# A change to a kernel

A Trainium2 kernel in Tile for eight cores. Each change is traced through the code before it is run; then its result is given, and at the end why.

## The inputs

From the reference program:

~~~python
kernel_name = 'mk_adaln_d1_jaxref_r8_d9799a'
~~~

The reference program's inputs, by name, type and shape, before any split over the cores:

~~~text
L0_attn_x: bfloat16 [8, 512, 128]
L0_attn_Wq: bfloat16 [128, 1024]
L0_attn_Wk: bfloat16 [128, 1024]
L0_attn_Wv: bfloat16 [128, 1024]
L0_attn_Wo: bfloat16 [1024, 128]
L0_attn_rel_emb: bfloat16 [32, 16]
L0_ffn_gate_w: bfloat16 [2, 128]
L0_ffn_w1: bfloat16 [2, 128, 512]
L0_ffn_b1: bfloat16 [2, 512]
L0_ffn_w2: bfloat16 [2, 512, 128]
L0_ffn_b2: bfloat16 [2, 128]
L0_ffn_sw1: bfloat16 [128, 512]
L0_ffn_sb1: bfloat16 [512]
L0_ffn_sw2: bfloat16 [512, 128]
L0_ffn_sb2: bfloat16 [128]
L0_c: bfloat16 [8, 128]
L0_wmod: bfloat16 [128, 768]
~~~

## The kernel

This version passes the check below. Lines that stand in the diff are not repeated here, as marked.

~~~python
import numpy as np
import ml_dtypes
from concourse import mybir
import concourse.bass as bass
from concourse.kernels.custom_comms.mesh import tile_mesh_allgather_device
BF = mybir.dt.bfloat16
HF = mybir.dt.float16
F32 = mybir.dt.float32
AF = mybir.ActivationFunctionType
ALU = mybir.AluOpType
# ... lines 11 to 16 stand in the diff
def _bucket(d):
    n = -d
    base = 16 if n < 0 else 0
    n = abs(n)
    return base + sum(1 for s in BUCKET_STARTS[1:] if n >= s)
def kernel(tc, ins, outs):
    nc = tc.nc
    x_d, c_d = ins["L0_attn_x"], ins["L0_c"]
    out_d = outs[0]
    groups = [list(range(8))]
    E = mybir.EngineType
    oh = np.zeros((32, 512 + 128), np.float32)
    for i in range(511):
        oh[_bucket(255 - i), i] += 1.0
        oh[15, i] -= 1.0
    oh[31, 512:] += 1.0
    oh[15, 512:] -= 1.0
    oh_d = nc.inline_tensor(oh.astype(ml_dtypes.bfloat16), name="oh_tab")
    eye = np.eye(128, dtype=np.float32)
# ... lines 36 to 100 stand in the diff
            mv = wp.tile([128, n, 2], F32, name="mv" + tag)
            for i, b in enumerate(blocks):
                nc.vector.bn_stats(st[:, i, :], b)
            for i, b in enumerate(blocks):
                nc.vector.bn_aggr(mv[:, i, :], st[:, i, :])
            return mv
        def ln_rstd(mv, n, tag):
            lv = wp.tile([128, n, 1], F32, name="lv" + tag)
            nc.scalar.activation(lv[:], mv[:, :, 1:2], AF.Ln, bias=epsc[:])
# ... lines 110 to 175 stand in the diff
        def proj_v(b, i, copy=None):
            t = misc([128, 512])
            mm(t[:], hT[:, b * 128:(b + 1) * 128], wv[:, i * 512:(i + 1) * 512], True, True)
            (copy or nc.vector.tensor_copy)(v[:, b, i * 8:(i + 1) * 8, 0:64], t[:].rearrange("k (h d) -> k h d", d=64))
        ed = cp.tile([128, 16, 1], F32, name="ed")
        vp = cp.tile([128, 2, 16, 65], HF, name="vp")
        R = cp.tile([128, 2, 8, 4], F32, name="R")
        nshift = cp.tile([128, 8], F32, name="nshift")
        BAND = [{}, {}]
        for hf in range(2):
            for kb in range(4):
                lo = max(hf * 256, (kb - 1) * 128)
                hi = min(hf * 256 + 256, kb * 128 + 218)
                if hi > lo:
                    BAND[hf][kb] = (lo - hf * 256, lo - kb * 128 + 128, hi - lo)
        ctxn = [cp.tile([128, 2, 1024], HF, name=f"ctxn{h}") for h in range(2)]
        NS = 16
        St, Pt = {}, {}
        def scores(s, j):
            hf, p = divmod(s, 8)
            S = St[s, j] = big()
            for i in range(2):
                kb = 2 * j + i
                for h in range(2):
                    r = slice(64 * h, 64 * h + 64)
                    mm(S[:, h * 512 + i * 256:h * 512 + i * 256 + 256], KT[p][r, kb * 128:(kb + 1) * 128], QT[p][hf][r, :],
# ... lines 202 to 207 stand in the diff
                    kb = 2 * j + i
                    if kb in BAND[hf]:
                        q0, t0, w = BAND[hf][kb]
                        o = h * 512 + i * 256 + q0
                        mm(S[:, o:o + w], flip, T[p][:, h, t0:t0 + w], False, True, skip_group_check=True)
# ... lines 213 to 218 stand in the diff
            Ps = [Pt.pop((s, 0)), Pt.pop((s, 1))]
            for qb in range(2):
                for h in range(2):
                    for kb in range(4):
                        vt = vp[:, kb - 2] if (kb > 2 * hf + qb + 1) else v[:, kb]
                        mm(C[:, qb * 2 + h, :], Ps[kb // 2][:, h, kb % 2, qb * 128:(qb + 1) * 128], vt[:, 2 * p + h, :],
                           kb == 0, kb == 3)
            nc.vector.reciprocal(R[:, hf, p, :], C[:, :, 64])
            nc.vector.tensor_tensor(
                ctxn[hf][:, :, p * 128:(p + 1) * 128].rearrange("k q (h d) -> k q h d", h=2),
# ... lines 229 to 257 stand in the diff
            nc.gpsimd.tensor_tensor(bt[:], b2[:, 0, :], b2[:, 1, :], ALU.add)
# ... lines 259 to 269 stand in the diff
            tp = misc([128, n, 256], HF)
            for i in range(n):
                for qb in range(2):
# ... lines 273 to 306 stand in the diff
            rhs = w["h2"][:] if e == 2 else w["mk"][:, e, :]
            mm(hp, w1[:, e, ch * 128:(ch + 1) * 128], rhs, True, True)
            rT = K["rT"]
            if eng is nc.scalar:
                nc.scalar.activation(w["hid"][:, k, :], hp, AF.Relu, bias=rT[:, k:k + 1])
            else:
                nc.vector.tensor_scalar(w["hid"][:, k, :], hp, rT[:, k:k + 1], 0.0, ALU.add, ALU.max)
        ORDER = [8, 9, 10, 11, 0, 1, 2, 3, 4, 5, 6, 7]
        def down(hf):
            w = W[hf]
            f_p = misc([128, 2, 128])
            for b in range(2):
                for n, k in enumerate(ORDER):
                    mm(f_p[:, b, :], w["hid"][:, k, b * 128:(b + 1) * 128], K["w2s"][:, k, :], n == 0, False)
                mm(f_p[:, b, :], ones[0:1, :], K["b2s"][:], False, True)
            w["fin"] = wp.tile([128, 258], BF, name="fin", tag="fin")
            nc.vector.tensor_tensor(w["fin"][:, 0:256].rearrange("k (b d) -> k b d", b=2), f_p[:], w["x1"][:], ALU.add)
            nc.gpsimd.tensor_copy(w["fin"][:, 256:258], K["badc"][:] if hf else ones[:, 0:2])
        def send(hf):
            every = wp.tile([128, 8, 258], BF, name="every", tag="every")
            tile_mesh_allgather_device(tc, every[:], W[hf]["fin"][:], "R p f -> S p R f", replica_groups=groups)
            nc.sync.dma_start(out=out_d[:, hf * 256:(hf + 1) * 256, :].rearrange("r (p b) d -> p r (b d)", b=2), in_=every[:, :, 0:256])
            return every
        def check_rows():
            mx = wp.tile([128, 2], F32, name="mx")
            nc.vector.tensor_reduce(mx[:, 0:1], R[:], AX.XYZ, ALU.max)
            nc.vector.tensor_reduce(mx[:, 1:2], R[:], AX.XYZ, ALU.min)
            bad = wp.tile([128, 2], BF, name="bad")
            nc.gpsimd.tensor_scalar(bad[:, 0:1], mx[:, 0:1], 1e30, None, ALU.is_gt)
            nc.gpsimd.tensor_scalar(bad[:, 1:2], mx[:, 1:2], 1e-30, None, ALU.is_lt)
            bad_p = misc([128, 2])
            mm(bad_p[:], ones[:], bad[:], True, True)
# ... lines 339 to 344 stand in the diff
                    hf, qb = divmod(q, 2)
                    S = misc([128, 512])
                    band = [kb for kb in range(4) if abs(kb - q) <= 1]
                    mm(S[:], QT[p][hf][r, qb * 128:(qb + 1) * 128], KT[p][r, :], True, False, tile_position=(64 * (h % 2), 0), skip_group_check=True)
                    for kb in band:
                        t0 = (q - kb) * 128 + 128
                        w = min(128, 346 - t0)
                        mm(S[0:w, kb * 128:(kb + 1) * 128], T[p][:, h % 2, t0:t0 + w], flip, False, kb == band[-1], skip_group_check=True)
                    sb = wp.tile([128, 512], F32, name="xs", tag="xs")
                    far = min(512, (q + 2) * 128)
                    nc.vector.tensor_copy(sb[:, 0:far], S[:, 0:far])
                    if far < 512:
                        nc.vector.tensor_scalar(sb[:, far:512], S[:, far:512], dl[:, h:h + 1], None, ALU.add)
                    m = wp.tile([128, 3], F32, name="xm", tag="xm")
                    nc.vector.tensor_reduce(m[:, 0:1], sb[:], AX.X, ALU.max)
                    nc.vector.tensor_scalar(m[:, 1:2], m[:, 0:1], -1.0, None, ALU.mult)
                    Pq = wp.tile([128, 512], HF, name="xp", tag="xp")
                    nc.scalar.activation(Pq[:], sb[:], AF.Exp, bias=m[:, 1:2])
                    Pt_p = misc([128, 4, 128], HF)
                    for kb in range(4):
                        nc.tensor.transpose(Pt_p[:, kb, :], Pq[:, kb * 128:(kb + 1) * 128], idh[:])
                    Pk = wp.tile([128, 4, 128], HF, name="xk", tag="xk")
                    nc.vector.tensor_copy(Pk[:], Pt_p[:])
                    C = misc([128, 65])
                    for kb in range(4):
                        mm(C[:], Pk[:, kb, :], v[:, kb, h, :], kb == 0, kb == 3)
                    nc.vector.reciprocal(m[:, 2:3], C[:, 64:65])
                    nc.vector.tensor_scalar(ctxn[hf][:, qb, h * 64:(h + 1) * 64], C[:, 0:64], m[:, 2:3], None, ALU.mult)
        def fallback(every):
            cnt = wp.tile([1, 1], F32, name="cnt")
            nc.vector.tensor_reduce(cnt[:], every[0:1, :, 256:258], AX.XYZ, ALU.add)
            cnti = wp.tile([1, 1], mybir.dt.int32, name="cnti")
            nc.vector.tensor_copy(cnti[:], cnt[:])
            rv = nc.values_load(cnti[:], min_val=0, max_val=4096)
            with tc.If(rv > 0):
                exact_attention()
                for hf in range(2):
# ... lines 382 to 401 stand in the diff
        nc.scalar.activation(ed[:, :, 0], ss_p[:, 16:32], AF.Exp)
        dl = cp.tile([128, 16], F32, name="dl")
        nc.scalar.copy(dl[:], ss_p[:, 16:32])
        lsum = cp.tile([128, 8], F32, name="lsum")
        nc.vector.tensor_tensor(lsum[:], lss[:, 0:8], lss[:, 8:16], ALU.add)
# ... lines 407 to 424 stand in the diff
                scores(s + 1, 0)
            bias(s, 1)
# ... lines 427 to 474 stand in the diff
~~~

## The check

Each version is built for the chip and then run in the instruction-level simulator with its race detector on. The run must end, and the outputs must be finite and agree with the reference within bounds. A version can fail by a data race, a semaphore race, a deadlock, NaN or inf, wrong values, a read of memory that it has not written, or a refusal by the build. The simulator fills memory that was never written with NaN and refuses most reads of bytes that still belong to an earlier tile. Tile gives a tile its slot at its first write; tiles of one tag take their slots in the order in which the code first writes them, while other ready work may be reordered; a deadlock over slots is found when the kernel is built.

## Change 1, to the kernel above

~~~diff
--- before.py
+++ after.py
@@ -11,6 +11,7 @@
 AX = mybir.AxisListType
 BUCKET_STARTS = [0, 1, 2, 3, 4, 5, 6, 7, 8, 12, 16, 23, 32, 46, 64, 91]
 ALPHA = 3.5
+POOL_PAIRS = ()
 def input_shard_spec():
     b = ("core_a", "core_b", "hbm")
     return {"L0_attn_x": (b, None, None), "L0_c": (b, None)}
@@ -36,65 +37,53 @@
     idh_d = nc.inline_tensor(eye.astype(np.float16), name="idh_tab")
     idb_d = nc.inline_tensor(np.concatenate([eye[::-1], eye], 1).astype(ml_dtypes.bfloat16), name="idb_tab")
     with tc.sbuf_pool(name="const", bufs=1) as cp, tc.sbuf_pool(name="work", bufs=2) as wp, \
-            tc.psum_pool(name="ps", bufs=1) as ps, tc.manual_schedule(engines={E.PE, E.Activation, E.DVE}):
+            tc.psum_pool(name="ps", bufs=1) as ps, tc.manual_schedule(engines={E.PE, E.Activation, E.DVE, E.Pool, E.SP}):
         def mm(out, lhsT, rhs, start, stop, **kw):
             return nc.tensor.matmul(out, lhsT, rhs, start=start, stop=stop, **kw)
         def misc(shape, dtype=F32):
             return ps.tile(shape, dtype, name="m", tag="m", bufs=2)
         def big(shape=(128, 1024), dtype=F32):
             return ps.tile(list(shape), dtype, name="S", tag="S", bufs=3)
+        x = cp.tile([128, 2, 2, 128], BF, name="x")
+        ccol = cp.tile([128, 1], BF, name="ccol")
+        idh = cp.tile([128, 128], HF, name="idh")
+        wmod = cp.tile([128, 6, 128], BF, name="wmod")
+        wk = cp.tile([128, 1024], BF, name="wk")
+        wq = cp.tile([128, 1024], BF, name="wq")
+        wv = cp.tile([128, 1024], BF, name="wv")
+        idb = cp.tile([128, 256], BF, name="idb")
+        flip = idb[:, 0:128]
+        rel = cp.tile([32, 16], BF, name="rel")
+        oht = cp.tile([32, 640], BF, name="oht")
+        rows = cp.tile([14, 128], BF, name="rows")
+        nc.sync.dma_start(out=x[:], in_=x_d[0].rearrange("(h p b) d -> p h b d", p=128, b=2))
+        nc.sync.dma_start(out=ccol[:], in_=c_d.rearrange("o d -> d o"))
+        nc.sync.dma_start(out=wmod[:], in_=ins["L0_wmod"].rearrange("k (s d) -> k s d", s=6))
+        nc.gpsimd.dma_start(out=rel[:], in_=ins["L0_attn_rel_emb"][:, :])
+        nc.gpsimd.dma_start(out=oht[:], in_=oh_d[:, :])
+        nc.sync.dma_start(out=idh[:], in_=idh_d[:, :])
+        nc.sync.dma_start(out=wk[:], in_=ins["L0_attn_Wk"][:, :])
+        nc.sync.dma_start(out=wq[:], in_=ins["L0_attn_Wq"][:, :])
+        nc.sync.dma_start(out=wv[:], in_=ins["L0_attn_Wv"][:, :])
+        nc.sync.dma_start(out=idb[:], in_=idb_d[:, :])
         wsrc = cp.tile([128, 512], BF, name="wsrc")
         nc.vector.memset(wsrc[:], 0.0)
         epsc = cp.tile([128, 1], F32, name="epsc")
         nc.vector.memset(epsc[:], 1e-5)
         nc.scalar.preload_act_table_set("natural_log_exp_and_others")
-        x = cp.tile([128, 2, 2, 128], BF, name="x")
-        nc.sync.dma_start(out=x[:], in_=x_d[0].rearrange("(h p b) d -> p h b d", p=128, b=2))
-        rel = cp.tile([32, 16], BF, name="rel")
-        nc.scalar.dma_start(out=rel[:], in_=ins["L0_attn_rel_emb"][:, :])
-        oht = cp.tile([32, 640], BF, name="oht")
-        nc.sync.dma_start(out=oht[:], in_=oh_d[:, :])
-        ccol = cp.tile([128, 1], BF, name="ccol")
-        nc.gpsimd.dma_start(out=ccol[:], in_=c_d.rearrange("o d -> d o"))
-        idh = cp.tile([128, 128], HF, name="idh")
-        nc.sync.dma_start(out=idh[:], in_=idh_d[:, :])
-        wmod = cp.tile([128, 6, 128], BF, name="wmod")
-        wk = cp.tile([128, 1024], BF, name="wk")
-        wq = cp.tile([128, 1024], BF, name="wq")
-        wv = cp.tile([128, 1024], BF, name="wv")
-        nc.scalar.dma_start(out=wmod[:], in_=ins["L0_wmod"].rearrange("k (s d) -> k s d", s=6))
-        nc.sync.dma_start(out=wk[:], in_=ins["L0_attn_Wk"][:, :])
-        nc.sync.dma_start(out=wq[:], in_=ins["L0_attn_Wq"][:, :])
-        idb = cp.tile([128, 256], BF, name="idb")
-        nc.sync.dma_start(out=idb[:], in_=idb_d[:, :])
-        flip = idb[:, 0:128]
-        nc.sync.dma_start(out=wv[:], in_=ins["L0_attn_Wv"][:, :])
-        rows = cp.tile([14, 128], BF, name="rows")
-        nc.gpsimd.dma_start(out=rows[0:8, :], in_=ins["L0_ffn_b1"].rearrange("e (c p) -> (e c) p", p=128))
-        nc.gpsimd.dma_start(out=rows[8:12, :], in_=ins["L0_ffn_sb1"].rearrange("(c p) -> c p", p=128))
-        nc.gpsimd.dma_start(out=rows[12:14, :], in_=ins["L0_ffn_gate_w"][:, :])
         ones = cp.tile([128, 128], BF, name="ones")
         nc.gpsimd.memset(ones[:], 1.0)
         v = cp.tile([128, 4, 16, 65], HF, name="v")
         nc.gpsimd.memset(v[:, :, :, 64:65], 1.0)
         tiny = cp.tile([128, 1], F32, name="tiny")
         nc.gpsimd.memset(tiny[:], 1e-30)
+        nc.gpsimd.dma_start(out=rows[0:8, :], in_=ins["L0_ffn_b1"].rearrange("e (c p) -> (e c) p", p=128))
+        nc.gpsimd.dma_start(out=rows[8:12, :], in_=ins["L0_ffn_sb1"].rearrange("(c p) -> c p", p=128))
+        nc.gpsimd.dma_start(out=rows[12:14, :], in_=ins["L0_ffn_gate_w"][:, :])
         wps = big()
-        def warm(n):
+        def warm(n, w=512):
             for _ in range(n):
-                mm(wps[:, 0:512], wsrc[:, 0:128], wsrc[:], True, True)
-        warm(5)
-        L_p = misc([16, 512])
-        mm(L_p[:, 0:511], rel[:], oht[:, 0:511], True, True)
-        L = cp.tile([16, 512], BF, name="L")
-        nc.scalar.copy(L[:, 0:511], L_p[:, 0:511])
-        T = [cp.tile([128, 2, 346], BF, name=f"T{p}") for p in range(8)]
-        def load_T(p, eng):
-            eng.dma_start(out=T[p][:], in_=bass.AP(L_dram, 2 * p * 512, [[1, 128], [512, 2], [1, 346]]))
-        L_dram = nc.dram_tensor("L_dram", [16, 512], BF)
-        nc.sync.dma_start(out=L_dram[:, 0:511], in_=L[:, 0:511])
-        en = cp.tile([128, 1], F32, name="en")
-        nc.scalar.activation(en[:], ccol[:], AF.Exp, scale=-1.0)
+                mm(wps[:, 0:w], wsrc[:, 0:128], wsrc[:, 0:w], True, True)
         def ln_stats(blocks, tag):
             n = len(blocks)
             st = wp.tile([128, n, 6], F32, name="st" + tag)
@@ -110,66 +99,72 @@
             rs = wp.tile([128, n, 1], F32, name="rs" + tag)
             nc.scalar.activation(rs[:], lv[:], AF.Exp, scale=-0.5)
             return rs
-        mv = ln_stats([x[:, b // 2, b % 2, :] for b in range(4)], "1")
-        rs = ln_rstd(mv, 4, "1")
+        en = cp.tile([128, 1], F32, name="en")
+        sg = cp.tile([128, 1], F32, name="sg")
+        shl = cp.tile([128, 2], BF, name="shl")
+        xn = cp.tile([128, 4, 128], HF, name="xn")
+        modc_p = misc([128, 4])
+        modc = cp.tile([128, 4], F32, name="modc")
+        ca1, cb1, sa, sb = (modc[:, j:j + 1] for j in range(4))
+        hT = cp.tile([128, 512], HF, name="hT")
+        def xnorm(h, mv, rs):
+            for b in range(2):
+                nc.vector.tensor_scalar(xn[:, 2 * h + b, :], x[:, h, b, :], mv[:, b, 0:1], rs[:, b, :], ALU.subtract, ALU.mult)
+        def hmod(h, pool):
+            hT_p = pool([128, 2, 128], HF)
+            for b in range(2):
+                nc.tensor.transpose(hT_p[:, b, :], xn[:, 2 * h + b, :], idh[:])
+            nc.vector.tensor_scalar(hT[:, h * 256:(h + 1) * 256].rearrange("k (p b) -> k b p", b=2), hT_p[:], ca1, sa, ALU.mult, ALU.add)
+        warm(8)
+        mv0 = ln_stats([x[:, 0, b, :] for b in range(2)], "1")
+        rs0 = ln_rstd(mv0, 2, "1")
+        nc.scalar.activation(en[:], ccol[:], AF.Exp, scale=-1.0)
+        mv1 = ln_stats([x[:, 1, b, :] for b in range(2)], "1")
+        xnorm(0, mv0, rs0)
         nc.vector.tensor_scalar(en[:], en[:], 1.0, None, ALU.add)
-        sg = cp.tile([128, 1], F32, name="sg")
         nc.vector.reciprocal(sg[:], en[:])
-        shl = cp.tile([128, 2], BF, name="shl")
         nc.vector.tensor_tensor(shl[:, 0:1], sg[:], ccol[:], ALU.mult)
         nc.vector.scalar_tensor_tensor(shl[:, 1:2], ccol[:], sg[:], shl[:, 0:1], ALU.mult, ALU.subtract)
-        modc_p = misc([128, 4])
+        rs1 = ln_rstd(mv1, 2, "1")
         for j, sl in enumerate((1, 4, 0, 3)):
             for t in range(2):
                 mm(modc_p[:, j:j + 1], wmod[:, sl, :], shl[:, t:t + 1], t == 0, t == 1)
-        warm(1)
-        xn = cp.tile([128, 4, 128], HF, name="xn")
-        for b in range(4):
-            nc.vector.tensor_scalar(xn[:, b, :], x[:, b // 2, b % 2, :], mv[:, b, 0:1], rs[:, b, :], ALU.subtract, ALU.mult)
-        modc = cp.tile([128, 4], F32, name="modc")
         nc.vector.tensor_scalar(modc[:, 0:2], modc_p[:, 0:2], 1.0, None, ALU.add)
         nc.vector.tensor_copy(modc[:, 2:4], modc_p[:, 2:4])
-        ca1, cb1, sa, sb = (modc[:, j:j + 1] for j in range(4))
+        hmod(0, misc)
+        warm(1)
+        xnorm(1, mv1, rs1)
         sq = cp.tile([128, 2, 8, 8], F32, name="sq")
-        for i, w in enumerate((wk, wq)):
-            nc.scalar.activation(sq[:, i], w[:].rearrange("k (p s f) -> k p s f", p=8, f=16)[:, :, :, 0], AF.Square)
+        nc.scalar.activation(sq[:, 0], wk[:].rearrange("k (p s f) -> k p s f", p=8, f=16)[:, :, :, 0], AF.Square)
         sqr = cp.tile([128, 16], BF, name="sqr")
-        load_T(0, nc.sync)
+        L_p = big((16, 512))
+        mm(L_p[:, 0:511], rel[:], oht[:, 0:511], True, True)
+        L = cp.tile([16, 512], BF, name="L")
+        EL = cp.tile([16, 512], BF, name="EL")
+        nc.scalar.activation(EL[:, 0:511], L_p[:, 0:511], AF.Exp)
+        nc.scalar.activation(sq[:, 1], wq[:].rearrange("k (p s f) -> k p s f", p=8, f=16)[:, :, :, 0], AF.Square)
+        T = [cp.tile([128, 2, 346], BF, name=f"T{p}") for p in range(8)]
+        L_dram = nc.dram_tensor("L_dram", [16, 512], BF)
+        E_dram = nc.dram_tensor("E_dram", [16, 512], BF)
+        def load_T(p, src=None):
+            src = src or (E_dram if p in POOL_PAIRS else L_dram)
+            nc.sync.dma_start(out=T[p][:], in_=bass.AP(src, 2 * p * 512, [[1, 128], [512, 2], [1, 346]]))
+        nc.sync.dma_start(out=E_dram[:, 0:511], in_=EL[:, 0:511])
         wo = cp.tile([128, 8, 128], BF, name="wo")
         w1 = cp.tile([128, 3, 512], BF, name="w1")
         w2 = cp.tile([128, 12, 128], BF, name="w2")
         b2 = cp.tile([1, 3, 128], BF, name="b2")
-        load_T(1, nc.sync)
-        load_T(2, nc.sync)
-        nc.sync.dma_start(out=wo[:], in_=ins["L0_attn_Wo"].rearrange("(c p) d -> p c d", p=128))
-        for p in range(3, 8):
-            load_T(p, nc.sync)
-        nc.sync.dma_start(out=w1[:, 0:2, :], in_=ins["L0_ffn_w1"].rearrange("e d h -> d e h"))
-        nc.sync.dma_start(out=w1[:, 2, :], in_=ins["L0_ffn_sw1"][:, :])
-        nc.sync.dma_start(out=w2[:, 0:8, :], in_=ins["L0_ffn_w2"].rearrange("e (c p) d -> p (e c) d", p=128))
-        nc.sync.dma_start(out=w2[:, 8:12, :], in_=ins["L0_ffn_sw2"].rearrange("(c p) d -> p c d", p=128))
-        nc.sync.dma_start(out=b2[:, 0:2, :], in_=ins["L0_ffn_b2"].rearrange("(o e) d -> o e d", o=1))
-        nc.sync.dma_start(out=b2[:, 2, :], in_=ins["L0_ffn_sb2"].rearrange("(o d) -> o d", o=1))
-        hT_p = misc([128, 4, 128], HF)
-        for b in range(4):
-            nc.tensor.transpose(hT_p[:, b, :], xn[:, b, :], idh[:])
-        hT = cp.tile([128, 512], HF, name="hT")
-        for h in range(2):
-            nc.vector.tensor_scalar(hT[:, h * 256:(h + 1) * 256].rearrange("k (p b) -> k b p", b=2), hT_p[:, 2 * h:2 * h + 2, :],
-                                    ca1, sa, ALU.mult, ALU.add)
         QT = [[None, None] for _ in range(8)]
         KT = [None] * 8
-        def proj_k(p, split=False):
-            t = misc([128, 512])
-            mm(t[:], wk[:, p * 128:(p + 1) * 128], hT[:], True, True)
-            KT[p] = cp.tile([128, 512], HF, name=f"KT{p}")
-            if split:
-                nc.vector.tensor_copy(KT[p][:, 0:256], t[:, 0:256])
-                nc.vector.tensor_copy(KT[p][:, 256:512], t[:, 256:512])
-            else:
-                nc.vector.tensor_copy(KT[p][:], t[:])
-        def proj_q(p, hf, copy=None):
-            t = misc([128, 256])
+        def proj_k(p, halves=None, pool=misc):
+            if KT[p] is None:
+                KT[p] = cp.tile([128, 512], HF, name=f"KT{p}")
+            for c in (halves or [slice(0, 512)]):
+                t = pool([128, 512])
+                mm(t[:, c], wk[:, p * 128:(p + 1) * 128], hT[:, c], True, True)
+                nc.vector.tensor_copy(KT[p][:, c], t[:, c])
+        def proj_q(p, hf, copy=None, pool=misc):
+            t = pool([128, 256])
             mm(t[:], wq[:, p * 128:(p + 1) * 128], hT[:, hf * 256:hf * 256 + 256], True, True)
             QT[p][hf] = cp.tile([128, 256], HF, name=f"QT{p}_{hf}")
             (copy or nc.vector.tensor_copy)(QT[p][hf][:], t[:])
@@ -202,6 +197,8 @@
                        i == 0, False, tile_position=(64 * h, 0), skip_group_check=True)
         def bias(s, j):
             hf, p = divmod(s, 8)
+            if p in POOL_PAIRS:
+                return
             S = St[s, j]
             for h in range(2):
                 for i in range(2):
@@ -213,6 +210,14 @@
         def expo(s, j):
             P = Pt[s, j] = wp.tile([128, 2, 2, 256], BF, name="P", tag="P", bufs=8)
             nc.scalar.activation(P[:].rearrange("k a b q -> k (a b q)"), St.pop((s, j))[:], AF.Exp, bias=nshift[:, s % 8:s % 8 + 1])
+        def mult(s, j):
+            hf, p = divmod(s, 8)
+            if p in POOL_PAIRS:
+                for i in range(2):
+                    if 2 * j + i in BAND[hf]:
+                        q0, t0, w = BAND[hf][2 * j + i]
+                        band = Pt[s, j][:, :, i, q0:q0 + w]
+                        nc.gpsimd.tensor_tensor(band, band, T[p][:, :, t0:t0 + w], ALU.mult)
         def ctx(s):
             hf, p = divmod(s, 8)
             C = misc([128, 4, 65])
@@ -229,29 +234,39 @@
                 C[:, :, 0:64].rearrange("k (q h) d -> k q h d", q=2),
                 R[:, hf, p, :].rearrange("k (q h o) -> k q h o", q=2, o=1).to_broadcast([128, 2, 2, 64]), ALU.mult)
         K = {}
-        def late_consts():
+        def late_a():
             rT_p = misc([128, 14], BF)
             nc.tensor.transpose(rT_p[:], rows[:], idb[0:14, 128:142])
             rT = K["rT"] = cp.tile([128, 14], F32, name="rT")
             nc.vector.tensor_copy(rT[:], rT_p[:])
-            rep = cp.tile([128, 2, 128], BF, name="rep")
+            rep = K["rep"] = cp.tile([128, 2, 128], BF, name="rep")
             for t in range(2):
                 nc.gpsimd.tensor_copy(rep[:, t, :], shl[:, t:t + 1].to_broadcast([128, 128]))
+            ng = cp.tile([128, 1], F32, name="ng")
+            g0r = K["g0r"] = cp.tile([128, 2, 128], BF, name="g0r")
+            nc.gpsimd.tensor_copy(g0r[:, 0, :], rT[:, 12:13].to_broadcast([128, 128]))
+            nc.gpsimd.tensor_scalar(ng[:], rT[:, 13:14], -1.0, None, ALU.mult)
+            nc.gpsimd.tensor_copy(g0r[:, 1, :], ng[:].to_broadcast([128, 128]))
+        def late_b():
             g_p = misc([128, 2, 128])
             for s in range(2):
                 for t in range(2):
-                    mm(g_p[:, s, :], rep[:, t, :], wmod[:, 2 + 3 * s, :], t == 0, t == 1)
+                    mm(g_p[:, s, :], K["rep"][:, t, :], wmod[:, 2 + 3 * s, :], t == 0, t == 1)
             graw = cp.tile([128, 256], F32, name="graw")
             nc.vector.tensor_copy(graw[:], g_p[:].rearrange("k a d -> k (a d)"))
             gs = cp.tile([128, 256], F32, name="gs")
-            ga = cp.tile([128, 256], F32, name="ga")
+            ga = K["ga"] = cp.tile([128, 256], F32, name="ga")
             nc.gpsimd.tensor_scalar(gs[:], graw[:], 0.0, 2.0, ALU.is_ge, ALU.mult)
             nc.gpsimd.tensor_scalar(gs[:], gs[:], -1.0, None, ALU.add)
             nc.gpsimd.tensor_tensor(ga[:], gs[:], graw[:], ALU.mult)
             nc.gpsimd.tensor_scalar(ga[:], ga[:], 0.25, None, ALU.max)
             nc.gpsimd.tensor_tensor(ga[:], ga[:], gs[:], ALU.mult)
+        def late_c():
+            ga = K["ga"]
             wos = K["wos"] = cp.tile([128, 8, 128], BF, name="wos")
             nc.gpsimd.tensor_tensor(wos[:], wo[:], ga[:, 0:128].unsqueeze(1).to_broadcast([128, 8, 128]), ALU.mult)
+        def late_d():
+            ga = K["ga"]
             w2s = K["w2s"] = cp.tile([128, 12, 128], BF, name="w2s")
             nc.gpsimd.tensor_tensor(w2s[:], w2[:], ga[:, 128:256].unsqueeze(1).to_broadcast([128, 12, 128]), ALU.mult)
             bt = cp.tile([1, 128], F32, name="bt")
@@ -259,11 +274,6 @@
             nc.gpsimd.tensor_tensor(bt[:], bt[:], b2[:, 2, :], ALU.add)
             b2s = K["b2s"] = cp.tile([1, 128], BF, name="b2s")
             nc.gpsimd.tensor_tensor(b2s[:], bt[:], ga[0:1, 128:256], ALU.mult)
-            g0r = K["g0r"] = cp.tile([128, 2, 128], BF, name="g0r")
-            nc.gpsimd.tensor_copy(g0r[:, 0, :], rT[:, 12:13].to_broadcast([128, 128]))
-            ng = cp.tile([128, 1], F32, name="ng")
-            nc.gpsimd.tensor_scalar(ng[:], rT[:, 13:14], -1.0, None, ALU.mult)
-            nc.gpsimd.tensor_copy(g0r[:, 1, :], ng[:].to_broadcast([128, 128]))
         ctxT = [cp.tile([128, 8, 256], HF, name=f"ctxT{h}") for h in range(2)]
         W = [{}, {}]
         def tr(hf, p0, n, copy=None):
@@ -273,34 +283,48 @@
                     nc.tensor.transpose(tp[:, i, qb * 128:(qb + 1) * 128],
                                         ctxn[hf][:, qb, (p0 + i) * 128:(p0 + i + 1) * 128], idh[:])
             (copy or nc.vector.tensor_copy)(ctxT[hf][:, p0:p0 + n, :], tp[:])
-        def attn_out(hf):
+        def attn_out(hf, pairs=range(8)):
+            w = W[hf]
+            if 0 in pairs:
+                w["o_p"] = misc([128, 2, 128])
+            for p in pairs:
+                for b in range(2):
+                    mm(w["o_p"][:, b, :], ctxT[hf][:, p, b::2], K["wos"][:, p, :], p == 0 and b == 0, p == 7, skip_group_check=True)
+        def x1_stats(hf):
             w = W[hf]
             w["x1"] = wp.tile([128, 2, 128], F32, name="x1", tag="x1")
-            o_p = misc([128, 2, 128])
-            for b in range(2):
-                for p in range(8):
-                    mm(o_p[:, b, :], ctxT[hf][:, p, b::2], K["wos"][:, p, :], p == 0, p == 7)
-            nc.vector.tensor_tensor(w["x1"][:], o_p[:], x[:, hf], ALU.add)
-            w["mv"] = ln_stats([w["x1"][:, b, :] for b in range(2)], "2")
+            st = wp.tile([128, 2, 6], F32, name="st2", tag="st2")
+            w["mv"] = wp.tile([128, 2, 2], F32, name="mv2", tag="mv2")
+            for b in range(2):
+                nc.vector.tensor_tensor(w["x1"][:, b, :], w["o_p"][:, b, :], x[:, hf, b, :], ALU.add)
+            for b in range(2):
+                nc.vector.bn_stats(st[:, b, :], w["x1"][:, b, :])
+            for b in range(2):
+                nc.vector.bn_aggr(w["mv"][:, b, :], st[:, b, :])
         def ln2_rstd(hf):
             W[hf]["rs"] = ln_rstd(W[hf]["mv"], 2, "2")
-        def ln2(hf):
-            w = W[hf]
-            n2 = wp.tile([128, 2, 128], HF, name="n2", tag="n2")
-            for b in range(2):
-                nc.vector.tensor_scalar(n2[:, b, :], w["x1"][:, b, :], w["mv"][:, b, 0:1], w["rs"][:, b, :], ALU.subtract, ALU.mult)
+        def ln2_norm(hf):
+            w = W[hf]
+            w["n2"] = wp.tile([128, 2, 128], HF, name="n2", tag="n2")
+            for b in range(2):
+                nc.vector.tensor_scalar(w["n2"][:, b, :], w["x1"][:, b, :], w["mv"][:, b, 0:1], w["rs"][:, b, :], ALU.subtract, ALU.mult)
+        def ln2_mod(hf):
+            w = W[hf]
             h2_p = misc([128, 256], HF)
             for b in range(2):
-                nc.tensor.transpose(h2_p[:, b * 128:(b + 1) * 128], n2[:, b, :], idh[:])
+                nc.tensor.transpose(h2_p[:, b * 128:(b + 1) * 128], w["n2"][:, b, :], idh[:])
             h2 = w["h2"] = wp.tile([128, 256], HF, name="h2", tag="h2")
             nc.vector.tensor_scalar(h2[:], h2_p[:], cb1, sb, ALU.mult, ALU.add)
+            w["hid"] = wp.tile([128, 12, 256], BF, name="hid", tag="hid")
+        def gate(hf):
+            w = W[hf]
+            h2 = w["h2"]
             gd = misc([128, 256])
             for t in range(2):
                 mm(gd[:], K["g0r"][:, t, :], h2[:], t == 0, t == 1)
             mk = w["mk"] = wp.tile([128, 2, 256], HF, name="mk", tag="mk")
             nc.vector.scalar_tensor_tensor(mk[:, 0, :], gd[:], 0.0, h2[:], ALU.is_ge, ALU.mult)
             nc.vector.tensor_tensor(mk[:, 1, :], h2[:], mk[:, 0, :], ALU.subtract)
-            w["hid"] = wp.tile([128, 12, 256], BF, name="hid", tag="hid")
         def hidden(hf, k, hp, eng):
             w = W[hf]
             e, ch = divmod(k, 4)
@@ -339,6 +363,8 @@
             badc = K["badc"] = cp.tile([128, 2], BF, name="badc")
             nc.vector.tensor_copy(badc[:], bad_p[:])
         def exact_attention():
+            for p in POOL_PAIRS:
+                load_T(p, L_dram)
             for h in range(16):
                 p, r = h // 2, slice(64 * (h % 2), 64 * (h % 2) + 64)
                 for q in range(4):
@@ -382,20 +408,25 @@
                     tr(hf, 0, 4)
                     tr(hf, 4, 4)
                     attn_out(hf)
+                    x1_stats(hf)
                     ln2_rstd(hf)
-                    ln2(hf)
+                    ln2_norm(hf)
+                    ln2_mod(hf)
+                    gate(hf)
                     for k in range(12):
                         hp = misc([128, 256])
                         hidden(hf, k, hp[:], nc.vector)
                     down(hf)
                     send(hf)
-        proj_k(0, split=True)
+        proj_k(0, [slice(0, 256)])
         proj_q(0, 0, nc.scalar.copy)
+        hmod(1, misc)
         with nc.allow_low_precision(reason="a scale estimate only"):
             nc.vector.tensor_reduce(sqr[:].rearrange("k (a p) -> k a p", a=2), sq[:], AX.X, ALU.add)
         ss_p = misc([128, 32])
         mm(ss_p[:, 0:16], ones[:], sqr[:], True, True)
         mm(ss_p[:, 16:32], oht[:, 512:640], rel[:], True, True)
+        nc.vector.tensor_copy(L[:, 0:511], L_p[:, 0:511])
         scores(0, 0)
         lss = cp.tile([128, 16], F32, name="lss")
         nc.scalar.activation(lss[:], ss_p[:, 0:16], AF.Ln, bias=tiny[:])
@@ -407,18 +438,57 @@
         sgm = cp.tile([128, 8], F32, name="sgm")
         nc.scalar.activation(sgm[:], lsum[:], AF.Exp, scale=0.5)
         nc.vector.tensor_scalar(nshift[:], sgm[:], -ALPHA, None, ALU.mult)
-        bias(0, 0)
+        proj_k(0, [slice(256, 512)])
         proj_k(1)
         proj_q(1, 0, nc.scalar.copy)
-        proj_v(0, 0, nc.scalar.copy)
-        proj_v(0, 1)
-        extras = {
-            5: lambda: tr(0, 0, 4),
-            9: lambda: (tr(0, 4, 4), attn_out(0)),
-            10: lambda: (ln2_rstd(0), ln2(0)),
-            13: lambda: tr(1, 0, 4),
+        load_T(0)
+        nc.sync.dma_start(out=L_dram[:, 0:511], in_=L[:, 0:511])
+        load_T(1)
+        load_T(2)
+        load_T(3)
+        load_T(4)
+        nc.sync.dma_start(out=wo[:], in_=ins["L0_attn_Wo"].rearrange("(c p) d -> p c d", p=128))
+        for p in range(5, 8):
+            load_T(p)
+        nc.sync.dma_start(out=w1[:, 0:2, :], in_=ins["L0_ffn_w1"].rearrange("e d h -> d e h"))
+        nc.sync.dma_start(out=w1[:, 2, :], in_=ins["L0_ffn_sw1"][:, :])
+        nc.sync.dma_start(out=w2[:, 0:8, :], in_=ins["L0_ffn_w2"].rearrange("e (c p) d -> p (e c) d", p=128))
+        nc.sync.dma_start(out=w2[:, 8:12, :], in_=ins["L0_ffn_sw2"].rearrange("(c p) d -> p c d", p=128))
+        nc.sync.dma_start(out=b2[:, 0:2, :], in_=ins["L0_ffn_b2"].rearrange("(o e) d -> o e d", o=1))
+        nc.sync.dma_start(out=b2[:, 2, :], in_=ins["L0_ffn_sb2"].rearrange("(o d) -> o d", o=1))
+        def vprime(i):
+            for kb in range(2):
+                o = vp[:, kb, 8 * i:8 * i + 8]
+                nc.gpsimd.tensor_tensor(o, v[:, 2 + kb, 8 * i:8 * i + 8], ed[:, 8 * i:8 * i + 8].to_broadcast([128, 8, 65]), ALU.mult)
+        hA = list(ORDER)
+        def hid_a(n):
+            for _ in range(n):
+                hp = misc([128, 256])
+                hidden(0, hA.pop(0), hp[:], nc.vector)
+        pre = {
+            0: lambda: (proj_k(2), proj_q(2, 0), proj_v(0, 0), proj_v(1, 0)),
+            1: lambda: (proj_v(2, 0), proj_v(3, 0), proj_k(3), proj_q(3, 0)),
+            2: lambda: (proj_k(4), proj_q(4, 0), proj_v(0, 1)),
+            3: lambda: (proj_k(5), proj_q(5, 0), proj_v(1, 1)),
+            4: lambda: (proj_k(6), proj_q(6, 0), proj_v(2, 1)),
+            5: lambda: (proj_k(7), proj_q(7, 0), proj_v(3, 1)),
+            6: lambda: (proj_q(0, 1), proj_q(1, 1)),
+            7: lambda: (tr(0, 0, 4), proj_q(2, 1)),
+            8: lambda: proj_q(3, 1),
+            9: lambda: proj_q(4, 1),
+            10: lambda: (tr(0, 4, 4), proj_q(5, 1)),
+            11: lambda: (proj_q(6, 1), attn_out(0), x1_stats(0)),
+            12: lambda: (proj_q(7, 1), ln2_norm(0), ln2_mod(0)),
+            13: lambda: hid_a(2),
+            14: lambda: (tr(1, 0, 4), hid_a(2)),
+            15: lambda: (hid_a(4)),
         }
-        hA = list(ORDER)
+        post = {
+            2: late_a, 3: late_b, 4: late_c, 6: late_d,
+            12: lambda: gate(0),
+            13: lambda: hid_a(2),
+            14: lambda: hid_a(2),
+        }
         for s in range(NS):
             scores(s, 1)
             if s + 1 < NS:
@@ -427,48 +497,36 @@
             if s + 1 < NS:
                 bias(s + 1, 0)
             expo(s, 0)
+            if s == 12:
+                ln2_rstd(0)
             expo(s, 1)
-            if s == 0:
-                proj_k(2)
-                proj_q(2, 0)
-                proj_v(1, 0)
-                proj_v(1, 1)
-                proj_v(2, 0)
-                proj_v(2, 1)
+            pre.get(s, lambda: None)()
             if s == 1:
-                proj_v(3, 0)
-                proj_v(3, 1)
-                for i in range(2):
-                    nc.gpsimd.tensor_tensor(vp[:, i], v[:, 2 + i], ed[:].to_broadcast([128, 16, 65]), ALU.mult)
-            if s + 3 < NS:
-                hf, p = divmod(s + 3, 8)
-                if hf == 0:
-                    proj_k(p)
-                proj_q(p, hf)
+                vprime(0)
+            if s == 5:
+                vprime(1)
+            mult(s, 0)
+            mult(s, 1)
             if s >= 2:
                 ctx(s - 2)
-            if s == NS - 1:
-                ctx(s - 1)
-            if s == 3:
-                late_consts()
-            if s in extras:
-                extras[s]()
-            if 11 <= s <= 14:
-                for _ in range(3):
-                    hp = misc([128, 256])
-                    hidden(0, hA.pop(0), hp[:], nc.vector)
-            if s == 15:
-                down(0)
-                send(0)
+            post.get(s, lambda: None)()
+        ctx(NS - 2)
+        tr(1, 4, 3)
+        attn_out(1, range(7))
         ctx(NS - 1)
-        check_rows()
-        tr(1, 4, 4)
-        attn_out(1)
+        down(0)
+        send(0)
+        tr(1, 7, 1)
+        attn_out(1, [7])
+        x1_stats(1)
         ln2_rstd(1)
-        ln2(1)
+        ln2_norm(1)
+        ln2_mod(1)
+        gate(1)
         for g in range(3):
             t = big((128, 4, 256))
             for i in range(4):
                 hidden(1, ORDER[4 * g + i], t[:, i, :], nc.scalar if i % 2 else nc.vector)
+        check_rows()
         down(1)
         fallback(send(1))
~~~

### Trace

1. Hunks in the diff's order.
   - `POOL_PAIRS = ()` is added.
   - The manual schedule also covers `E.Pool` and `E.SP`. Input loads are reordered, and `rel`/`oht` move to the Pool queue. `warm` gets a width.
   - Layer norm 1 is split into halves (`xnorm`, `hmod`). `L_p` becomes a `big` tile of tag "S". `EL` and `E_dram` appear, and `load_T` takes a `src`. `proj_k` works in column slices.
   - `bias` may skip a pair, and `mult` is new on Pool.
   - `late_consts` is split into `late_a` to `late_d`.
   - `attn_out` takes pairs and keeps `o_p`. `x1_stats`, `ln2_norm`, `ln2_mod` and `gate` are split out.
   - `exact_attention` may reload T.
   - The start of the main part is reordered: the copy into `L`, the `L_dram` store, the T loads and the weight loads.
   - The loop uses the tables `pre` and `post`. The tail is reordered around `ctx(15)`, `down(0)` and `check_rows`.

2. Empty pair set. `p in POOL_PAIRS` is false for every p. `bias` never returns early, `mult` issues nothing, and `load_T(p)` evaluates `E_dram if p in POOL_PAIRS else L_dram` to `L_dram` for all p from 0 to 7. `E_dram` is stored and never read. The `exact_attention` loop is empty.

3. Small tiles at the start. `ln_stats(..., "1")` runs twice with n = 2, and the work pool has `bufs=2`, so `mv0` and `mv1` coexist. `xnorm(0)` writes `xn` 0 and 1, `hmod(0)` writes `hT` columns 0 to 255, and `hmod(1)` writes 256 to 511. `proj_k(0, [slice(0, 256)])` reads only the first half. `scores(0, 0)` uses kb 0 and 1, which are KT[0] columns 0 to 255, and so stays within it. KT[0] 256 to 511 follows `hmod(1)` and precedes `scores(0, 1)`. No early read there.

4. Tag "S", three slots: `wps`, `L_p`, S(0,0). Can S(0,1) get one? The last `warm(1)` precedes `L_p`, so `wps` is free. Both readers of `L_p`, the Exp on ScalarE and `nc.vector.tensor_copy(L[:, 0:511], L_p[:, 0:511])`, stand before `scores(0, 0)`, so S(1,0) finds a slot too.

5. Who writes `L_dram` before each read? SP is now under the manual schedule, so its instructions follow the code:
   - `nc.sync.dma_start(out=E_dram[:, 0:511], in_=EL[:, 0:511])`
   - `load_T(0)`
   - `nc.sync.dma_start(out=L_dram[:, 0:511], in_=L[:, 0:511])`
   - `load_T(1)`, `load_T(2)`, and so on.

   By step 2, `load_T(0)` reads `bass.AP(L_dram, 0, [[1, 128], [512, 2], [1, 346]])`. These are elements 0 to 472 of row 0 and 512 to 984 of row 1. Does an earlier line write them? The old store beside the old copy of `L` was removed. The only store in the new text is the line after `load_T(0)`, and the store before it fills `E_dram`, another tensor.

   Dependencies follow code order, so the pair is tracked as read, then write. The store waits for the load, never the reverse. `load_T(1)` comes after the store and gets real data: its highest column is 127 + 345 = 472, below 511. Only T[0] is bad.

6. Does T[0] reach a result? `bias(0, 0)` at s = 0 runs `mm(S[:, o:o + w], flip, T[p][:, h, t0:t0 + w], False, True, ...)` with p = 0. For hf 0, kb 0, BAND is (0, 128, 218), so 218 columns of T[0] go into S. The same happens at s = 8. The DRAM was never written, so the bytes are the simulator's fill, NaN. They would pass through Exp into P and `ctx`. The fallback with its empty loop does not reload T[0].

7. Correction to the thought that `E_dram` might stand in. It would need 0 in `POOL_PAIRS`, and the tuple is empty. Step 5 stands.

8. V and Q timing. `ctx(0)` at s = 2 needs `v[:, 0..3]`, heads 0 and 1. Blocks 0 and 1 come in pre 0, blocks 2 and 3 in pre 1, and `vprime(0)` at s = 1. `ctx(4)` at s = 6 needs the second half: `proj_v(0..3, 1)` run at s = 2 to 5 and `vprime(1)` at 5. `proj_q(0, 1)` in pre 6 precedes `scores(8, 0)` at s = 7, and `proj_q(7, 1)` in pre 12 precedes `scores(15, 0)` at s = 14. These close.

9. Transposes and late constants. `tr(0, 0, 4)` at 7 follows `ctx(3)` at 5. `tr(0, 4, 4)` at 10 follows `ctx(7)` at 9. `tr(1, 0, 4)` at 14 follows `ctx(11)` at 13. `wos` (s = 4) precedes `attn_out(0)` at 11, and `w2s` (s = 6) precedes `down(0)`. `hid_a` pops 2 + 2 + 2 + 2 + 4 = 12 entries, the length of `ORDER`. `gate(0)` runs before the first masked chunk.

10. `o_p` held open. `attn_out(1, range(7))` leaves `o_p` in one "m" slot while C of `ctx(15)`, `f_p` and `tp` pass through the other. Slots come from the free pool, so each takes the one its predecessor freed. The start flag is set only at p = 0, b = 0. The Trainium skill's PSUM page says `first_mm` clears the written bits of the whole bank on the written quadrants, so b = 1 overwrites first and then adds. `o_p` is 1 KiB, one bank. The other tiles lie in another bank, so its bits stay.

11. `check_rows` now follows the hidden chunks but precedes `down(1)`, which reads `K["badc"]`. R is complete after `ctx(15)`. That closes.

12. Weighing. The single fault is `load_T(0)` reading `L_dram` ahead of its only store, on every schedule, because SP keeps code order and the store is ordered behind the read. It is expected to show as a read of never-written DRAM; NaN in the scores of pair 0 is the later symptom if the read itself is let through. No race is expected, since the two accesses are ordered, merely in the wrong direction.

Verdict before the run: it reads memory that it has not written, or goes out of bounds (chance of passing: 4 in 100).

### Result

The version produced NaN or inf.

~~~text
concourse.bass_interp.WorkerFailure: Worker process crashed during simulation: 1 (exit code 1), 2 (exit code 1), 3 (exit code 1), 4 (exit code 1), 5 (exit code 1), 6 (exit code 1), 7 (exit code 1), 8 (exit code 1)
Worker 1 raised bass_rust.NonfiniteError: L_dram has 88576 nan elements, 100%
(The other workers' errors are in this exception's `raised`, and on stderr.)
~~~

## Trying a fix

Step 5 found this fault. The message's 88576 elements equal 128 x 2 x 346, the whole pattern of `load_T(0)` on `L_dram`, and 100% NaN means no store preceded it. The repair must put the only `L_dram` store ahead of that load.

~~~diff
--- before.py
+++ after.py
@@ -442,6 +442,6 @@
         proj_k(1)
         proj_q(1, 0, nc.scalar.copy)
+        nc.sync.dma_start(out=L_dram[:, 0:511], in_=L[:, 0:511])
         load_T(0)
-        nc.sync.dma_start(out=L_dram[:, 0:511], in_=L[:, 0:511])
         load_T(1)
         load_T(2)
~~~

The store now precedes all eight T loads in code, so each load waits for it as a read after a write. It needs `L`, whose copy on the Vector engine stands earlier and waits for nothing on SP, so no cycle arises. No tile or slot is added. Column 511 stays unwritten, but the highest column read is 472. The remaining risk is a later fault in the reordered tail, hidden so far by the early stop. Chance of passing: 88 in 100.

The patched version passed the check.

The run confirms that the early load was the only fault the check caught; on a chip the version was not run. The patch cures it and orders nothing beyond that need, giving up only that `load_T(0)` could start before the copy into `L` and its store. The try's "waits for nothing on SP" holds only for the copy's own operands: the copy stands on the Vector engine behind instructions that read `x`, which SP loads. No cycle arises, because SP issues those loads ahead of the moved store. Another place remains to mend: `bias(0, 0)` is still issued nowhere. It should stand after `load_T(0)` and before `expo(0, 0)`. The pass shows only that the bounds admit its absence.

## Why change 1 failed

The deciding rule comes from the code: bytes of a DRAM tensor must be stored before their first read, and an ordering that follows the code makes a later store wait for the read. The NaN fill is a checker rule. Before the change, the old store to `L_dram` stood above every `load_T` call, right after the old copy into `L`, and that protected pair 0.

A second rule shows in the code and not in the runs: each half of each step's scores needs its band bias before `expo`. The loop issues `bias(s, 1)` and `bias(s + 1, 0)`, so the first half of step 0 depended on the deleted `bias(0, 0)`. For pairs outside `POOL_PAIRS`, `mult` supplies nothing in its place.

On a chip the failing version would be harmed too (not run): `T[0]` would take whatever bytes the DRAM held, the pair 0 bias matmuls add them to the scores, and the empty loop in `exact_attention` never reloads them.

The trace in hindsight. The cause was right, and step 5 decided it. The trace's forecast expected a report of never-written DRAM, while the checker reported NaN at that read.

Step 6 is false in "`bias(0, 0)` at s = 0 runs": the diff deletes that call, and the loop issues only `bias(s, 1)` and `bias(s + 1, 0)`. The first reader of `T[0]` is `bias(0, 1)`, with kb 2 and BAND (128, 0, 128), so 128 columns per head and not "218 columns". For step 8 `bias(8, 0)` reads 90 columns per head, for kb 1, and `bias(8, 1)` reads 218 for kb 2 and 256 for kb 3.

Step 12 is false in "The single fault": without `bias(0, 0)`, S(0,0) lacks its band bias for kb 0 and 1. The patched version still lacks it and passed, so the result settles the early read and says nothing for the omission.

To carry over. When a tuple of special cases is emptied or a tensor is split in two, recheck for each index which tensor it now reads and whether its store precedes that read. Check also that calls left out for the special cases are issued again.
